# A change to a kernel

A Trainium2 kernel in raw Bass. Each change is traced through the code before it is run; then its result is given, and at the end why.

## The inputs

The reference program's inputs, by name, type and shape:

~~~text
L0_attn_x: float32 [4, 1024, 256]
L0_attn_Wz_f: float32 [256, 256]
L0_attn_bz_f: float32 [256]
L0_attn_Wh_f: float32 [256, 256]
L0_attn_bh_f: float32 [256]
L0_attn_Wz_b: float32 [256, 256]
L0_attn_bz_b: float32 [256]
L0_attn_Wh_b: float32 [256, 256]
L0_attn_bh_b: float32 [256]
L0_attn_W_out: float32 [512, 256]
L0_attn_b_out: float32 [256]
L0_ffn_wf: float32 [256, 256]
L0_ffn_uf: float32 [256, 256]
L0_ffn_bf: float32 [256]
L0_ffn_wi: float32 [256, 256]
L0_ffn_ui: float32 [256, 256]
L0_ffn_bi: float32 [256]
L0_ffn_wc: float32 [256, 256]
L0_ffn_uc: float32 [256, 256]
L0_ffn_bc: float32 [256]
L0_ffn_wo: float32 [256, 256]
L0_ffn_uo: float32 [256, 256]
L0_ffn_bo: float32 [256]
L0_ffn_in_c: float32 [256]
L0_c: float32 [4, 256]
L0_wmod: float32 [256, 1536]
L1_attn_Wq: float32 [256, 256]
L1_attn_Wk: float32 [256, 256]
L1_attn_Wv: float32 [256, 256]
L1_attn_lq1: float32 [8]
L1_attn_lq2: float32 [8]
L1_attn_lk1: float32 [8]
L1_attn_lk2: float32 [8]
L1_attn_Wo: float32 [256, 256]
L1_attn_bo: float32 [256]
L1_attn_ln1_g: float32 [256]
L1_attn_ln1_b: float32 [256]
L1_attn_ln2_g: float32 [256]
L1_attn_ln2_b: float32 [256]
L1_attn_W1: float32 [1024, 256]
L1_attn_b1: float32 [1024]
L1_attn_W2: float32 [256, 1024]
L1_attn_b2: float32 [256]
L1_ffn_w_red: float32 [256, 16]
L1_ffn_wg: float32 [8, 16]
L1_ffn_W1: float32 [8, 256, 512]
L1_ffn_b1: float32 [8, 512]
L1_ffn_W2: float32 [8, 512, 256]
L1_ffn_b2: float32 [8, 256]
L1_c: float32 [4, 256]
L1_wmod: float32 [256, 1536]
~~~

## The kernel

This version passes the check below. Parts that the changes do not touch are left out, as marked.

~~~python
from contextlib import ExitStack
import numpy as np
import concourse.bass as bass
from concourse import mybir
F32 = mybir.dt.float32
U32 = mybir.dt.uint32
I32 = mybir.dt.int32
ALU = mybir.AluOpType
ACT = mybir.ActivationFunctionType
AX = mybir.AxisListType
P = 128
B, S, DM = 4, 1024, 256
# ... lines 13 to 18 left out
EPS = 1e-5
LAMBDA_INIT = 0.8 - 0.6 * float(np.exp(-0.3 * 1.0))
# ... lines 21 to 30 left out
class Steps:
    def __init__(self, eng, sem, base=0):
        self.eng, self.sem, self.base, self.n = eng, sem, base, 0
    def did(self, ins):
        ins.then_inc(self.sem, 1)
        self.n += 1
        return self.base + self.n
    def then(self, ins):
        self.eng.wait_ge(self.sem, self.did(ins))
class Core:
# ... lines 41 to 46 left out
    def hold(self, eng, sem, value):
        eng.wait_ge(sem, value)
        eng.sem_inc(self.passed, 1)
    def sem(self, name):
        return self.ctx.enter_context(self.nc.semaphore(name))
# ... lines 52 to 56 left out
def gru_stats(c, dve, order, b):
    for t in range(TB):
        last = order.did(dve.bn_stats(c.gru_stats[:, t, :], x_tile(c, b, t)))
    c.hold(dve, order.sem, last)
# ... lines 61 to 63 left out
def gru_normalize(c, dve, b):
    dve.wait_ge(c.gru_rstd_ready, b + 1)
    for t in range(TB):
        last = dve.tensor_scalar(c.gru_xhat[:, t, :], x_tile(c, b, t), c.gru_mv[:, t, 0:1], c.gru_rs[:, t:t + 1],
                                 ALU.subtract, ALU.mult)
        if t % TJ == TJ - 1:
            last.then_inc(c.gru_xhat_ready, 1)
def gru_rstd(c, pool, b):
    c.hold(pool, c.gru_stats_ready, b + 1)
    pool.tensor_scalar(c.gru_ve[:], c.gru_mv[:, :, 1], EPS, None, ALU.add).then_inc(c.gru_pool_order, 1)
    pool.wait_ge(c.gru_pool_order, b + 1)
    pool.tensor_tensor(c.gru_rs[:], c.gru_ve[:], c.mhalf[:, 0:TB], ALU.pow).then_inc(c.gru_rstd_ready, 1)
def x_tile(c, b, t):
    return c.X[:, b * TJ + (t // TJ * TH + t % TJ), :]
def setup(c):
    nc, d = c.nc, c.d
    c.X = c.sb("X", [P, TILES, DM])
# ... lines 81 to 84 left out
    c.mhalf = c.sb("mhalf", [P, P])
# ... lines 86 to 101 left out
    with ExitStack() as own:
# ... lines 103 to 112 left out
        rows_stored, dve_order, ident_clear = c.sem("rows_stored"), c.sem("dve_order0"), c.sem("ident_clear")
        with nc.Block() as block:
            def load_x(eng, b, sem):
                for h in range(HALVES):
                    at = h * TH + b * TJ
                    eng.dma_start(c.X[:, at:at + TJ, :], d["x"][b, h * TJ * P:(h + 1) * TJ * P, :].rearrange(
                        "(t p) n -> p t n", p=P)).then_inc(sem, 16)
            @block.sync
            def _(sp):
# ... lines 122 to 128 left out
                sp.dma_start(c.wo[:, 4, :], r.broadcast_to([P, DM])).then_inc(c.gru_w_loaded, 16)
# ... lines 130 to 135 left out
                sp.dma_start(c.rows0[:], rows_dram[:, 0:2, :].unsqueeze(0).broadcast_to([P, B, 2, DM])
                             ).then_inc(c.rows_loaded, 16)
                sp.dma_start(c.rows1[:], rows_dram[:, 2:8, :].unsqueeze(0).broadcast_to([P, B, 6, DM])
                             ).then_inc(c.rows_loaded, 16)
            @block.gpsimd
            def _(pool):
                pool.memset(c.ones[:], 1.0)
                pool.memset(c.mhalf[:], -0.5)
# ... lines 144 to 171 left out
            def clamp_gate(dve, order, gate):
                order.then(dve.tensor_scalar(mag[:], gate, -1.0, None, ALU.mult))
                order.did(dve.scalar_tensor_tensor(mag[:], gate, 0.25, mag[:], ALU.max, ALU.max))
                order.then(dve.tensor_scalar(sgn[:], gate, 0.0, 2.0, ALU.is_ge, ALU.mult))
                order.then(dve.scalar_tensor_tensor(gate, sgn[:], 1.0, mag[:], ALU.subtract, ALU.mult)
                           )
            @block.vector
            def _(dve):
                order = Steps(dve, dve_order)
# ... lines 181 to 184 left out
                for q, name in enumerate(("bz_f", "bz_b")):
                    dve.tensor_scalar(c.nbz[:, q, :], c.cols[:, COL[name]:COL[name] + KD], -1.0, None, ALU.mult)
                dve.wait_ge(colp_ready, 1)
                for n, (l, j) in enumerate(COL_PARTS):
                    dve.tensor_scalar(c.modT[l][:, j * KD:(j + 1) * KD, :], colp[:, n], float(j in (1, 4)), None, ALU.add)
                for n in range(4):
                    dve.wait_ge(rowp_ready, n + 1)
                    order.then(dve.tensor_copy(rows[:, 2 * n:2 * n + 2, :],
# ... lines 193 to 195 left out
                for j in (3, 6):
                    dve.tensor_scalar(rows[:, j, :], rows[:, j, :], 1.0, None, ALU.add).then_inc(rows_ready, 1)
                clamp_gate(dve, order, rows[:, 4:8:3, :])
                dve.wait_ge(dve_order, order.n)
                dve.sem_inc(rows_ready, 1)
def gru(c):
    nc, d = c.nc, c.d
    c.phase = "gru_"
    with ExitStack() as own:
# ... lines 205 to 219 left out
        dve_order = c.sem("gru_dve_order")
# ... lines 221 to 224 left out
        with nc.Block() as block:
            @block.gpsimd
            def _(pool):
                pool.wait_ge(c.gru_w_loaded, 48)
                pool.wait_ge(c.rows_loaded, 32)
                def do_row(b, more):
# ... lines 231 to 234 left out
                    pool.tensor_tensor(wo_b[:], wo[:], ga.broadcast_to([P, 5, DM]), ALU.mult).then_inc(wo_ready, 1)
                batch_rows(pool, do_row)
            @block.scalar
            def _(act):
                def by_feature(b):
                    for n in range(4):
                        k, q = n // 2, n % 2
                        c.hold(act, tp_ready, b * 4 + n + 1)
# ... lines 243 to 309 left out
            def _(dve):
# ... lines 311 to 313 left out
                def do_row(b, more):
                    order = Steps(dve, dve_order, b * 16)
                    for u in range(4):
                        s = u % 2
                        dve.wait_ge(gates_ready, 4 + b * 16 + u * 4 + 4)
                        order.then(dve.scalar_tensor_tensor(SG[:, s, :], SG[:, s, :], 0.5, R[:, s, :], ALU.min, ALU.add))
                        order.then(dve.tensor_tensor(SG[:, s, :], SG[:, s, :], Z[:, s, :], ALU.mult))
# ... lines 321 to 323 left out
                        dve.tensor_tensor_scan(H[:, u, :], a, v, 0.0, ALU.mult, ALU.add).then_inc(scan_ready, 1)
# ... lines 325 to 329 left out
                    for n in range(4):
                        dve.wait_ge(op_ready, b * 4 + n + 1)
                        xs = c.X[:, bass.ds(b * TJ + (2 * n // TJ * TH + 2 * n % TJ), 2), :]
                        dve.tensor_tensor(xs, op[:, n % 2], xs, ALU.add).then_inc(op_free, 1)
                batch_rows(dve, do_row)
def ffn(c):
# ... lines 336 to 338 left out
    with ExitStack() as own:
# ... lines 340 to 360 left out
        dve_order, pool_order = c.sem("ffn_dve_order"), c.sem("ffn_pool_order")
        with nc.Block() as block:
            @block.sync
            def _(sp):
                sp.dma_start(bo[:], d["rows"][ROW["bo_ffn"]:ROW["bo_ffn"] + 1, :]).then_inc(w_loaded, 16)
                sp.wait_ge(zero_ready, 1)
                sp.dma_start(c.sorted_h.rearrange("(n p) m -> p n m", p=P),
                             zero[:].unsqueeze(1).broadcast_to([P, NT, DM])).then_inc(cleared, 16)
                sp.wait_ge(cleared, 16)
            @block.gpsimd
            def _(pool):
                pool.memset(zero[:], 0.0).then_inc(zero_ready, 1)
                def rstd(it):
                    c.hold(pool, stats_ready, it + 1)
                    pool.tensor_scalar(ve[:], mv[:, :, 1], EPS, None, ALU.add).then_inc(pool_order, 1)
                    pool.wait_ge(pool_order, it + 1)
                    pool.tensor_tensor(rs[:], ve[:], c.mhalf[:, 0:TJ], ALU.pow).then_inc(rstd_ready, 1)
                with pool.Fori(0, HALVES) as h:
# ... lines 379 to 381 left out
                    for n in range(8):
                        pool.wait_ge(tanh_ready, h * 8 + n + 1)
                        pool.tensor_tensor(Y[:, n % 2], Y[:, n % 2],
                                           c.rows0[:, n // 2, 1:2, :].broadcast_to([P, 2, DM]),
                                           ALU.mult).then_inc(scaled_ready, 1)
            @block.scalar
            def _(act):
                def evacuate(it, b):
                    for k in range(KD):
                        c.hold(act, tp_ready, it * 2 + k + 2)
# ... lines 392 to 461 left out
            def _(dve):
                def layernorm(it):
                    for t in range(TJ):
                        dve.bn_stats(stats[:, t, :], c.X[:, it * TJ + t, :]).then_inc(dve_order, 1)
                    c.hold(dve, dve_order, it * TJ + TJ)
# ... lines 467 to 471 left out
                    for t in range(TJ):
                        last = dve.tensor_scalar(xhat[:, t, :], c.X[:, it * TJ + t, :], mv[:, t, 0:1],
                                                 rs[:, t:t + 1], ALU.subtract, ALU.mult)
                    last.then_inc(xhat_ready, 1)
                def update(h, b, ch):
                    state = cT[:, :, ch * CH:(ch + 1) * CH]
                    dve.wait_ge(gates_ready, h * 2 * B + b * 2 + ch + 1)
                    dve.tensor_tensor(G[:, ch, 2], G[:, ch, 1], G[:, ch, 2], ALU.mult)
                    dve.tensor_tensor(state, G[:, ch, 0], state, ALU.mult).then_inc(c.updated, 1)
                    dve.wait_ge(c.updated, h * 2 * B + b * 2 + ch + 1)
                    dve.tensor_tensor(state, state, G[:, ch, 2], ALU.add).then_inc(c_ready, 1)
                dve.sem_inc(y_free, 2)
                with dve.Fori(0, HALVES) as h:
                    for ch in range(2):
                        dve.tensor_copy(cT[:, :, ch * CH:(ch + 1) * CH],
                                        c.cols[:, COL["in_c"]:COL["in_c"] + KD].unsqueeze(2).broadcast_to([P, KD, CH])
# ... lines 488 to 495 left out
                    for n in range(8):
                        xs = c.X[:, bass.ds(h * TH + 2 * n, 2), :]
                        dve.wait_ge(scaled_ready, h * 8 + n + 1)
                        dve.tensor_tensor(xs, xs, Y[:, n % 2], ALU.add).then_inc(y_free, 1)
H_, D_, DV = 16, 8, 16
NH = 2 * H_
GB = 16
G8 = P // GB
def attention_setup(c):
# ... lines 505 to 516 left out
    loaded, dve_order, exp_ready = c.sem("as_loaded"), c.sem("as_dve_order"), c.sem("as_exp_ready")
    c.credit = {n: c.sem("attn_" + n) for n in ("norm1_ready", "cp_ready")}
    with nc.Block() as block:
        @block.sync
        def _(sp):
# ... lines 522 to 528 left out
            sp.dma_start(lam_in[:].rearrange("p a b n -> p (a b n)"),
                         d["lam"].rearrange("a n -> (a n)").unsqueeze(0).broadcast_to([P, 4 * D_])).then_inc(loaded, 16)
            sp.wait_ge(loaded, 16 * 8)
        @block.scalar
        def _(act):
            act.wait_ge(dve_order, 2)
            act.activation(lam[:, 2:4], lam[:, 0:2], ACT.Exp).then_inc(exp_ready, 1)
        @block.vector
        def _(dve):
            order = Steps(dve, dve_order)
            dve.sem_inc(c.credit["norm1_ready"], 2)
            dve.sem_inc(c.credit["cp_ready"], 2)
            dve.wait_ge(loaded, 16 * 8)
            order.then(dve.tensor_tensor(lam_in[:, 0], lam_in[:, 0], lam_in[:, 1], ALU.mult))
            order.then(dve.tensor_reduce(lam[:, 0:2], lam_in[:, 0], AX.X, ALU.add))
            dve.wait_ge(exp_ready, 1)
            order.then(dve.scalar_tensor_tensor(lam[:, 0:1], lam[:, 3:4], LAMBDA_INIT, lam[:, 2:3],
                                                ALU.subtract, ALU.subtract))
            dve.tensor_scalar(c.combine[:, 1, :], c.combine[:, 1, :], lam[:, 0:1], None, ALU.mult)
def attention(c, h, own):
    nc = c.nc
    c.phase = "at_"
    AREA = TH * DM
    area0 = c.sb("area0", [P, AREA], ctx=own)
    area1 = c.sb("area1", [P, 2 * AREA], ctx=own)
    area2 = c.sb("area2", [P, 2 * AREA], ctx=own)
    tok = area0[:].rearrange("p (k t r g) -> p k t r g", k=KD, t=TJ, r=B)
    OT = area0[:].rearrange("p (a r g j) -> p a r g j", a=H_, r=4, g=GB)
    QK = area1[:].rearrange("p (n t d) -> p n t d", n=2 * NH, t=TH)
    VS = area1[:, 0:AREA].rearrange("p (u G n) -> p u G n", u=2, G=G8)
    VT = area1[:, AREA:].rearrange("p (g t d) -> p g t d", g=GB, t=TH)
    PN = area1[:, 0:AREA // 2].rearrange("p (s k n a) -> p s k n a", s=2, k=2, a=H_)
    attT = area1[:, AREA // 2:AREA * 3 // 4].rearrange("p (s t a) -> p s t a", s=2, t=TH)
    O = area1[:, AREA * 3 // 4:AREA].rearrange("p (s n) -> p s n", s=2)
    OK = area1[:, 0:AREA].rearrange("p (u G a d) -> p u G a d", u=2, G=G8, a=H_)
    QT = area2[:, 0:AREA].rearrange("p (g n) -> p g n", n=NH)
    KT = area2[:, AREA:].rearrange("p (g n) -> p g n", n=NH)
    oT = area2[:, 0:AREA].rearrange("p (k t r n g) -> p k t r n g", k=KD, t=4, r=4, g=2)
    SQ = area2[:, AREA:].rearrange("p (u n) -> p u n", u=2)
    stats = c.sb("stats", [P, 2, TJ, 6], ctx=own)
    mv = c.sb("mv", [P, 2, TJ, 2], ctx=own)
    ve = c.sb("ve", [P, 2, TJ], ctx=own)
    rs = c.sb("rs", [P, 2, TJ], ctx=own)
    xhat = area2[:, 0:TJ * DM].rearrange("p (t n) -> p t n", t=TJ)
    Kbd = c.sb("Kbd", [P, 2, G8, P], ctx=own)
    Qs = c.sb("Qs", [P, 2, G8, NH], ctx=own)
    Vbd = c.sb("Vbd", [P, 2, TH, P], ctx=own)
    T = c.sb("T", [P, 2, 4 * G8, NH], ctx=own)
    mx = c.sb("mx", [P, 2, 4 * G8], ctx=own)
    Z = c.sb("Z", [P, 2, 2, 4 * G8], ctx=own)
    ss = c.sb("ss", [P, 2, P], ctx=own)
    rr = c.sb("rr", [P, 2, P], ctx=own)
    work = c.ps("work", [P, 6, 512], ctx=own)
    tp = c.ps("tp", [P, KD, 512], ctx=own)
    SC = work[:, 0:4, 0:G8 * NH]
    CP = [work[:, 4, 0:4 * 64], tp[:, 0, 0:4 * 64]]
    PV = [work[:, 5], tp[:, 1]]
    QK0, HD0, V0, VT0, O0, F0, P0, JOBS = 0, 16, 32, 40, 48, 56, 64, 72
    by_act = [n < HD0 or (n % 2 == 0 and n < P0) for n in range(JOBS)]
    ACTS, DVES = sum(by_act), JOBS - sum(by_act)
    def emptied(n):
        return sum(1 for m in range(n + 1) if by_act[m] == by_act[n])
    sem = lambda n: c.sem("attn_" + n)
    stats_ready, rstd_ready = sem("stats_ready"), sem("rstd_ready")
    xn_ready, h1_ready, xhat_ready = sem("xn_ready"), sem("h1_ready"), sem("xhat_ready")
    tp_ready, hT_ready = sem("tp_ready"), sem("hT_ready")
    full, empty_a, empty_d = sem("bank_full"), sem("bank_empty_act"), sem("bank_empty_dve")
    kbd_ready, q_ready, vbd_ready = sem("kbd_ready"), sem("q_ready"), sem("vbd_ready")
    s_ready, s_free, t_ready, e_ready, rz_ready = sem("s_ready"), sem("s_free"), sem("t_ready"), sem("e_ready"), sem("rz_ready")
    norm0_ready, norm1_ready, cp_ready = sem("norm0_ready"), c.credit["norm1_ready"], c.credit["cp_ready"]
# ... lines 599 to 605 stand in the diff
        eng.wait_ge(*emptied_by(n, hh))
    def rounds(eng, do_round):
        with eng.Fori(0, GB // 2 - 1) as i2:
            for s in range(2):
                do_round(i2 * 2 + s, s, True)
        for s in range(2):
            do_round(GB - 2 + s, s, False)
    LN = [(0, 0), (0, 1), (1, 0), (0, 2), (1, 1), (0, 3), (1, 2), (1, 3)]
    with nc.Block() as block:
        def empty(n, copy):
            bank = work[:, n % 6, :]
            if n < V0:
                q, j = ((QT, n - HD0) if n < HD0 + 8 else (KT, n - HD0 - 8))
                return copy(q[:, :, 4 * j:4 * j + 4].rearrange("p g n -> p n g"),
                            bank.rearrange("p (n g) -> p n g", n=4))
            if n < VT0:
                u, G = (n - V0) // 4, 2 * ((n - V0) % 4)
                return copy(VS[:, u, G:G + 2, :], bank.rearrange("p (G n) -> p G n", G=2))
            if n < O0:
                u, d0 = (n - VT0) // 4, 4 * ((n - VT0) % 4)
                v = bank.rearrange("p (d r g j) -> p d r g j", d=4, r=2, g=GB)
                for r in range(2):
                    at = 8 * u + 4 * r
                    last = copy(VT[:, :, at:at + 4, d0:d0 + 4].rearrange("p g j d -> p d g j"), v[:, :, r])
                return last
            if n < F0:
                u, a = (n - O0) // 4, 4 * ((n - O0) % 4)
                return copy(OK[:, u, :, a:a + 4, :].rearrange("p G a d -> p a G d"),
                            bank.rearrange("p (a G d) -> p a G d", a=4, G=G8))
            u, k, g2 = (n - F0) // 4, (n - F0) // 2 % 2, (n - F0) % 2
            return copy(oT[:, k, :, 2 * u:2 * u + 2, :, g2], bank.rearrange("p (t r n) -> p t r n", t=4, r=2))
        @block.gpsimd
        def _(pool):
            order = Steps(pool, pool_order, h * 16)
            def rstd(n):
                kind, b = LN[n]
                c.hold(pool, stats_ready, h * 8 + n + 1)
                order.then(pool.tensor_scalar(ve[:, kind], mv[:, kind, :, 1], EPS, None, ALU.add))
                pool.tensor_tensor(rs[:, kind], ve[:, kind], c.mhalf[:, 0:TJ], ALU.pow).then_inc(rstd_ready, 1)
            def affine(b):
                part = c.H1[:, b * TJ:(b + 1) * TJ, :]
                pool.wait_ge(xn_ready, h * B + b + 1)
                order.then(pool.tensor_tensor(part, part, c.rows1[:, b, 1:2, :].broadcast_to([P, TJ, DM]), ALU.mult))
                pool.tensor_tensor(part, part, c.rows1[:, b, 0:1, :].broadcast_to([P, TJ, DM]),
                                   ALU.add).then_inc(h1_ready, 1)
            rstd(0)
            affine(0)
            rstd(1)
            affine(1)
            rstd(2)
            rstd(3)
            affine(2)
            rstd(4)
            rstd(5)
            affine(3)
            rstd(6)
            rstd(7)
            def spread_v(i, s):
                pool.tensor_tensor(Vbd[:, s].rearrange("p t (G d) -> p t G d", d=DV),
                                   VT[:, bass.ds(i, 1), :, :].rearrange("p g t d -> p (g t) d").unsqueeze(2).broadcast_to([P, TH, G8, DV]),
                                   c.maskV[:].unsqueeze(1).unsqueeze(3).broadcast_to([P, TH, G8, DV]),
                                   ALU.mult).then_inc(vbd_ready, 1)
            emptied_wait(pool, O0 - 2, h)
            c.hold(pool, *emptied_by(O0 - 1, h))
            pool.memset(attT, 0.0).then_inc(padded, 1)
            for i in range(2):
                spread_v(i, i)
            def normalize(i, s):
                pool.wait_ge(rz_ready, h * GB + i + 1)
                pool.wait_ge(cp_ready, h * GB + i + 1)
                pool.tensor_tensor(PN[:, s, 1], T[:, s, :, H_:NH],
                                   Z[:, s, 1, :].unsqueeze(2).broadcast_to([P, 4 * G8, H_]),
                                   ALU.mult).then_inc(norm1_ready, 1)
            def do_round(i, s, more):
                if more or s == 0:
                    normalize(i + 1, 1 - s)
                if more:
                    pool.wait_ge(pv_ready, h * GB + i + 1)
# ... lines 684 to 695 stand in the diff
                for k in range(KD):
                    act.wait_ge(tp_ready, h * 2 * B + 2 * b + k + 1)
                    g, o = COL["ln1_g"] + k, COL["ln1_b"] + k
                    act.activation(tok[:, k, :, b, :], tp[:, k, :].rearrange("p (t g) -> p t g", t=TJ), ACT.Identity,
                                   bias=c.cols[:, o:o + 1], scale=c.cols[:, g:g + 1]).then_inc(hT_ready, 1)
            def copy(out, in_):
                return act.copy(out, in_)
            for b in range(B):
                to_hT(b)
                for t in range(TJ):
                    n = QK0 + b * TJ + t
                    act.wait_ge(full, h * JOBS + n + 1)
                    copy(QK[:, :, n, :], work[:, n % 6, :].rearrange("p (n d) -> p n d", d=D_)).then_inc(empty_a, 1)
            for n in range(HD0, O0):
                if by_act[n]:
                    act.wait_ge(full, h * JOBS + n + 1)
                    empty(n, copy).then_inc(empty_a, 1)
            def take_q(i, s):
                c.hold(act, empty_d, h * DVES + emptied(V0 - 1))
                copy(Qs[:, s], QT[:, bass.ds(i * G8, G8), :]).then_inc(q_ready, 1)
            for i in range(2):
                take_q(i, i)
            def exponent(i, s):
                act.wait_ge(t_ready, h * GB + i + 1)
                act.activation(T[:, s], T[:, s], ACT.Exp).then_inc(e_ready, 1)
            def take_att(i, s):
                act.wait_ge(cp_ready, h * GB + i + 3)
                copy(attT[:, s, :, 0:H_], CP[s].rearrange("p (t a) -> p t a", a=H_)).then_inc(att_ready, 1)
            def do_round(i, s, more):
                if more:
                    c.hold(act, s_ready, h * GB + i + 1)
                    take_q(i + 2, s)
                if more or s == 0:
                    exponent(i + 1, 1 - s)
                act.wait_ge(pv_ready, h * GB + i + 1)
                copy(O[:, s], PV[s]).then_inc(o_copied, 1)
                if more or s == 0:
                    take_att(i + 1, 1 - s)
                c.hold(act, o_turned, h * GB + i + 1)
                copy(OT[:, :, :, bass.ds(i, 1), :].rearrange("p a r g j -> p (r g) j a"),
                     PV[s].rearrange("p (r j a) -> p r j a", r=4, j=4)[:, :, :, 0:H_]).then_inc(o_ready, 1)
            exponent(0, 0)
            act.wait_ge(padded, h + 1)
            take_att(0, 0)
            rounds(act, do_round)
            for u in range(2):
                for n in range(O0 + 4 * u, O0 + 4 * u + 4):
                    if by_act[n]:
                        act.wait_ge(full, h * JOBS + n + 1)
                        empty(n, copy).then_inc(empty_a, 1)
# ... lines 746 to 751 stand in the diff
                    empty(n, copy).then_inc(empty_a, 1)
        @block.tensor
        def _(pe):
            def bank_free(n):
                if n >= 6:
                    emptied_wait(pe, n - 6, h)
            for b in range(B):
                pe.wait_ge(xhat_ready, h * B + b + 1)
                if b:
                    pe.wait_ge(hT_ready, h * 2 * B + 2 * b)
                for k in range(KD):
                    for t in range(TJ):
                        last = pe.transpose(tp[:, k, t * P:(t + 1) * P], xhat[:, t, k * P:(k + 1) * P], c.ident[:])
                    last.then_inc(tp_ready, 1)
                pe.wait_ge(hT_ready, h * 2 * B + 2 * b + 2)
                for t in range(TJ):
                    n = QK0 + b * TJ + t
                    bank_free(n)
                    for k in range(KD):
                        last = pe.matmul(work[:, n % 6, :], tok[:, k, t, b, :], c.w_qk[:, k, :],
                                         start=(k == 0), stop=(k == KD - 1))
                    last.then_inc(full, 1)
            emptied_wait(pe, HD0 - 1, h)
            for n in range(HD0, V0):
                bank_free(n)
                for q in range(4):
                    hd = 4 * (n - HD0) + q
                    last = pe.transpose(work[:, n % 6, q * P:(q + 1) * P], QK[:, hd].rearrange("p t d -> p (t d)"), c.ident[:])
                last.then_inc(full, 1)
            eight = tok.rearrange("p k t (u r) (n g) -> p k t u (r n) g", u=2, g=2)
            for n in range(V0, VT0):
                u, G = (n - V0) // 4, 2 * ((n - V0) % 4)
                bank_free(n)
                for q in range(2):
                    for k in range(KD):
                        last = pe.matmul(work[:, n % 6, q * DM:(q + 1) * DM], eight[:, k, (G + q) % 4, u, :, (G + q) // 4],
                                         c.w_v[:, k, :], start=(k == 0), stop=(k == KD - 1))
                last.then_inc(full, 1)
            for n in range(VT0, O0):
                u, d0 = (n - VT0) // 4, 4 * ((n - VT0) % 4)
                if n in (VT0, VT0 + 4):
                    emptied_wait(pe, V0 + 4 * u + 2, h)
                    emptied_wait(pe, V0 + 4 * u + 3, h)
                bank_free(n)
                v = VS[:, u].rearrange("p G (n d) -> p (G n) d", d=DV)
                for q in range(4):
                    last = pe.transpose(work[:, n % 6, q * P:(q + 1) * P], v[:, :, d0 + q], c.ident[:])
                last.then_inc(full, 1)
            emptied_wait(pe, O0 - 2, h)
            emptied_wait(pe, O0 - 1, h)
            def scores(i, s):
                pe.wait_ge(kbd_ready, h * GB + i + 1)
                c.hold(pe, q_ready, h * GB + i + 1)
                for g in range(G8):
                    for q in range(4):
                        rows = slice(32 * q, 32 * q + 32)
                        j, g2 = g // 2, g % 2
                        last = pe.matmul(SC[NH * j:NH * (j + 1), q, g2 * P:(g2 + 1) * P], Qs[rows, s, g, :],
                                         Kbd[rows, s, g, :], start=True, stop=True)
                last.then_inc(s_ready, 1)
            def combine(i, s):
                pe.wait_ge(norm0_ready, h * GB + i + 1)
                pe.wait_ge(norm1_ready, h * GB + i + 3)
# ... lines 815 to 822 left out
            def do_round(i, s, more):
                pe.wait_ge(vbd_ready, h * GB + i + 1)
                pe.wait_ge(att_ready, h * GB + i + 1)
# ... lines 826 to 830 left out
                if more:
                    pe.wait_ge(s_free, h * GB + i + 2)
# ... lines 833 to 835 left out
                pe.wait_ge(o_copied, h * GB + i + 1)
# ... lines 837 to 840 left out
            pe.wait_ge(s_free, h * GB + 1)
# ... lines 842 to 844 left out
            pe.wait_ge(o_ready, h * GB + GB)
# ... lines 846 to 853 left out
            for n in range(F0, P0):
                u, k, G = (n - F0) // 4, (n - F0) // 2 % 2, 4 * ((n - F0) % 2)
                bank_free(n)
                pe.wait_ge(ok_ready, h * 2 + u + 1)
# ... lines 858 to 873 left out
                    last = pe.matmul(work[:, n % 6, q * DM:(q + 1) * DM], c.ones[:], c.bo1[:], start=False, stop=True)
                last.then_inc(full, 1)
        @block.vector
        def _(dve):
            order = Steps(dve, dve_order, h * (8 + 2 * GB))
            def layernorm(n):
                kind, b = LN[n]
                if kind == 1:
                    dve.wait_ge(h1_ready, h * B + b + 1)
                src = [c.X[:, h * TH + (b * TJ + t), :] if kind == 0 else c.H1[:, b * TJ + t, :] for t in range(TJ)]
                for t in range(TJ):
                    last = dve.bn_stats(stats[:, kind, t, :], src[t])
                c.hold(dve, dve_order, order.did(last))
                for t in range(TJ):
                    last = dve.bn_aggr(mv[:, kind, t, :], stats[:, kind, t, :])
                last.then_inc(stats_ready, 1)
                dve.wait_ge(rstd_ready, h * 8 + n + 1)
                if kind == 1 and b:
                    dve.wait_ge(tp_ready, h * 2 * B + 2 * b)
                for t in range(TJ):
                    dst = c.H1[:, b * TJ + t, :] if kind == 0 else xhat[:, t, :]
                    last = dve.tensor_scalar(dst, src[t], mv[:, kind, t, 0:1], rs[:, kind, t:t + 1],
                                             ALU.subtract, ALU.mult)
                last.then_inc(xn_ready if kind == 0 else xhat_ready, 1)
            for n in range(8):
                layernorm(n)
            for n in range(HD0, O0):
                if not by_act[n]:
                    dve.wait_ge(full, h * JOBS + n + 1)
                    empty(n, dve.tensor_copy).then_inc(empty_d, 1)
            def spread_k(i, s):
                dve.tensor_tensor(Kbd[:, s].rearrange("p g (t n) -> p g t n", t=4),
                                  KT[:, bass.ds(i * G8, G8), :].unsqueeze(2).broadcast_to([P, G8, 4, NH]),
                                  c.maskK[:].unsqueeze(1).unsqueeze(3).broadcast_to([P, G8, 4, NH]),
                                  ALU.mult).then_inc(kbd_ready, 1)
            emptied_wait(dve, V0 - 2, h)
            for i in range(2):
                spread_k(i, i)
            def do_round(i, s, more):
                flat = T[:, s].rearrange("p (r g) n -> p r (g n)", r=4)
                at = h * (8 + 2 * GB) + 8 + 2 * i
                dve.wait_ge(s_ready, h * GB + i + 1)
                dve.wait_ge(norm1_ready, h * GB + i + 1)
                dve.tensor_scalar(flat, SC, 0.0, -FMAX, ALU.min, ALU.max).then_inc(dve_order, 1)
                dve.wait_ge(dve_order, at + 1)
                dve.scalar_tensor_tensor(flat, SC, 0.0, flat, ALU.max, ALU.add).then_inc(s_free, 1)
                dve.wait_ge(s_free, h * GB + i + 1)
                dve.tensor_reduce(mx[:, s], T[:, s], AX.X, ALU.max).then_inc(dve_order, 1)
                dve.wait_ge(dve_order, at + 2)
                dve.tensor_scalar(mx[:, s], mx[:, s], FMAX, None, ALU.min).then_inc(c.clamped, 1)
                dve.wait_ge(c.clamped, h * GB + i + 1)
                dve.scalar_tensor_tensor(T[:, s], T[:, s], FMAX, mx[:, s].unsqueeze(2).broadcast_to([P, 4 * G8, NH]),
                                         ALU.min, ALU.subtract).then_inc(t_ready, 1)
                if more:
                    spread_k(i + 2, s)
                dve.wait_ge(e_ready, h * GB + i + 1)
                dve.tensor_reduce(Z[:, s, 0], T[:, s], AX.X, ALU.add).then_inc(c.summed, 1)
                dve.wait_ge(c.summed, h * GB + i + 1)
                dve.reciprocal(Z[:, s, 1], Z[:, s, 0]).then_inc(rz_ready, 1)
                dve.wait_ge(rz_ready, h * GB + i + 1)
                dve.wait_ge(cp_ready, h * GB + i + 1)
                dve.tensor_tensor(PN[:, s, 0], T[:, s, :, 0:H_],
# ... lines 936 to 953 stand in the diff
                    empty(n, dve.tensor_copy).then_inc(empty_d, 1)
            for n in range(P0, JOBS):
                m = 2 * (n - P0)
                dve.wait_ge(full, h * JOBS + n + 1)
                dve.tensor_tensor(c.H1[:, m:m + 2, :], c.H1[:, m:m + 2, :],
                                  work[:, n % 6, :].rearrange("p (q n) -> p q n", q=2), ALU.add).then_inc(empty_d, 1)
FF = 1024
def mlp(c, h, own):
    nc, d = c.nc, c.d
    c.phase = "ml_"
    MF = FF // P
    w1 = c.sb("w1", [P, KD, FF], ctx=own)
    w2 = c.sb("w2", [P, MF, DM], ctx=own)
    b2 = c.sb("b2", [1, DM], ctx=own)
    stats = c.sb("stats", [P, TJ, 6], ctx=own)
    mv = c.sb("mv", [P, TJ, 2], ctx=own)
    ve = c.sb("ve", [P, TJ], ctx=own)
    rs = c.sb("rs", [P, TJ], ctx=own)
    xhat = c.sb("xhat", [P, 2, TJ, DM], ctx=own)
    hT = c.sb("hT", [P, 2, KD, TJ * P], ctx=own)
    rT = c.sb("rT", [P, 2, MF, TJ * P], ctx=own)
    tp = c.ps("tp", [P, KD, 512], ctx=own)
    f1 = c.ps("f1", [P, 4, 512], ctx=own)
    f2 = c.ps("f2", [P, 2, 2, DM], ctx=own)
    sem = lambda n: c.sem("mlp_" + n)
    w_loaded, stats_ready, rstd_ready, xhat_ready = sem("w_loaded"), sem("stats"), sem("rstd"), sem("xhat")
    tp_ready, hT_ready, f1_ready, rT_ready = sem("tp"), sem("hT"), sem("f1"), sem("rT")
    f2_ready, f2_free = sem("f2"), sem("f2_free")
    dve_order, pool_order, sum_order = sem("dve_order"), sem("pool_order"), sem("sum_order")
    with nc.Block() as block:
        @block.sync
        def _(sp):
            sp.dma_start(w1[:], d["w1"].rearrange("(k p) n -> p k n", p=P)).then_inc(w_loaded, 16)
            sp.dma_start(w2[:], d["w2"].rearrange("(k p) n -> p k n", p=P)).then_inc(w_loaded, 16)
            sp.dma_start(b2[:], d["rows"][ROW["b2_attn"]:ROW["b2_attn"] + 1, :]).then_inc(w_loaded, 16)
        @block.gpsimd
        def _(pool):
            for b in range(B):
                c.hold(pool, stats_ready, h * B + b + 1)
                pool.tensor_scalar(ve[:], mv[:, :, 1], EPS, None, ALU.add).then_inc(pool_order, 1)
                pool.wait_ge(pool_order, h * B + b + 1)
                pool.tensor_tensor(rs[:], ve[:], c.mhalf[:, 0:TJ], ALU.pow).then_inc(rstd_ready, 1)
        @block.scalar
        def _(act):
            for b in range(B):
                for k in range(KD):
                    act.wait_ge(tp_ready, h * 2 * B + 2 * b + k + 1)
                    g, o = COL["ln2_g"] + k, COL["ln2_b"] + k
                    act.activation(hT[:, b % 2, k, :], tp[:, k, :], ACT.Identity,
                                   bias=c.cols[:, o:o + 1], scale=c.cols[:, g:g + 1]).then_inc(hT_ready, 1)
                if b >= 2:
                    act.wait_ge(f2_ready, h * 2 * B + 2 * (b - 1))
                for m in range(MF):
                    act.wait_ge(f1_ready, h * B * MF + b * MF + m + 1)
                    col = COL["b1"] + m
                    act.activation(rT[:, b % 2, m, :], f1[:, m % 4, :], ACT.Relu,
                                   bias=c.cols[:, col:col + 1]).then_inc(rT_ready, 1)
        @block.tensor
        def _(pe):
            def up(b):
                pe.wait_ge(xhat_ready, h * B + b + 1)
# ... lines 1015 to 1047 left out
        def _(dve):
            def layernorm(b):
                for t in range(TJ):
                    last = dve.bn_stats(stats[:, t, :], c.H1[:, b * TJ + t, :])
                last.then_inc(dve_order, 1)
                c.hold(dve, dve_order, h * B + b + 1)
# ... lines 1054 to 1059 left out
                for t in range(TJ):
                    last = dve.tensor_scalar(xhat[:, b % 2, t, :], c.H1[:, b * TJ + t, :], mv[:, t, 0:1],
                                             rs[:, t:t + 1], ALU.subtract, ALU.mult)
# ... lines 1063 to 1065 left out
            for b in range(B):
                if b + 2 < B:
                    layernorm(b + 2)
                for n in range(2):
                    m = 2 * b + n
                    y = c.H1[:, 2 * m:2 * m + 2, :]
                    xs = c.X[:, bass.ds(h * TH + 2 * m, 2), :]
                    dve.wait_ge(f2_ready, h * 2 * B + m + 1)
                    dve.tensor_tensor(y, y, f2[:, n], ALU.add).then_inc(f2_free, 1)
                    dve.wait_ge(f2_free, h * 2 * B + m + 1)
                    dve.tensor_tensor(y, y, c.rows1[:, b, 2:3, :].broadcast_to([P, 2, DM]), ALU.mult
                                      ).then_inc(sum_order, 1)
                    dve.wait_ge(sum_order, h * 2 * B + m + 1)
                    dve.tensor_tensor(xs, xs, y, ALU.add)
E_, HM, GR = 8, 512, 16
NT = TILES + E_ - 1
def moe(c, out):
# ... lines 1083 to 1086 left out
    sem = lambda n: c.sem("moe_" + n)
    with ExitStack() as own:
# ... lines 1089 to 1097 left out
        with ExitStack() as st:
# ... lines 1099 to 1133 left out
            dve_order, pool_order, sent = sem("dve_order"), sem("pool_order"), sem("sent")
# ... lines 1135 to 1138 left out
            with nc.Block() as block:
                @block.sync
                def _(sp):
# ... lines 1142 to 1146 left out
                    sp.dma_start(b1[:].rearrange("p e n -> p (e n)"), d["moe_b1"].rearrange("e n -> (e n)").unsqueeze(0)
                                 .broadcast_to([P, E_ * HM])).then_inc(w_loaded, 16)
                    sp.dma_start(b2[:].rearrange("p e n -> p (e n)"), d["moe_b2"].rearrange("e n -> (e n)").unsqueeze(0)
                                 .broadcast_to([P, E_ * DM])).then_inc(w_loaded, 16)
                @block.gpsimd
                def _(pool):
                    pool.memset(full1[:], 1.0).then_inc(const_ready, 1)
                    pool.memset(upper[:], 1.0).then_inc(pool_order, 1)
# ... lines 1155 to 1158 left out
                    pool.wait_ge(pool_order, 1)
                    pool.affine_select(out=upper[:], in_=upper[:], compare_op=ALU.is_gt, fill=0.0,
                                       base=0, pattern=[[1, P]], channel_multiplier=-1).then_inc(const_ready, 1)
                    def rstd(q, s):
                        c.hold(pool, stats_ready, q + 1)
                        pool.tensor_scalar(ve[:, s], mv[:, s, :, 1], EPS, None, ALU.add).then_inc(pool_order, 1)
                        pool.wait_ge(pool_order, q + 2)
                        pool.tensor_tensor(rs[:, s], ve[:, s], c.mhalf[:, 0:TJ], ALU.pow).then_inc(rstd_ready, 1)
                    with pool.Fori(0, HALVES) as hh:
                        rstd(hh * B, 0)
                        for b in range(B):
# ... lines 1170 to 1172 left out
                            c.hold(pool, xhat_ready, hh * B + b + 1)
                            pool.tensor_tensor(rows, xhat[:, b % 2], c.rows1[:, b, 4:5, :].broadcast_to([P, TJ, DM]),
                                               ALU.mult).then_inc(rows_scaled, 1)
                            c.hold(pool, rows_scaled, hh * B + b + 3)
                            pool.tensor_tensor(rows, rows, c.rows1[:, b, 3:4, :].broadcast_to([P, TJ, DM]),
                                               ALU.add).then_inc(rows_ready, 1)
# ... lines 1179 to 1185 left out
                def _(act):
                    act.wait_ge(norm_ready, 1)
                    act.activation(wsq[:], np_[0:GR, 0:E_], ACT.Sqrt).then_inc(sqrt_ready, 1)
# ... lines 1189 to 1235 left out
                def _(dve):
                    order = Steps(dve, dve_order)
                    dve.wait_ge(r_loaded, 32)
                    dve.tensor_tensor(wsq[:], wgT[:], wgT[:], ALU.mult).then_inc(wsq_ready, 1)
                    dve.wait_ge(sqrt_ready, 1)
                    order.then(dve.tensor_scalar(wsq[:], wsq[:], 1e-4, None, ALU.max))
                    order.then(dve.reciprocal(wsq[:], wsq[:]))
                    dve.tensor_tensor(wgT[:], wgT[:], wsq[:], ALU.mult).then_inc(wg_ready, 1)
                    dve.sem_inc(lp_free, 1)
                    dve.sem_inc(rows_scaled, 2)
                    def layernorm(q, s):
                        for t in range(TJ):
                            last = dve.bn_stats(stats[:, s, t, :], c.X[:, q * TJ + t, :])
                        last.then_inc(ln_order, 1)
                        c.hold(dve, ln_order, q + 1)
# ... lines 1251 to 1255 left out
                        for t in range(TJ):
                            last = dve.tensor_scalar(xhat[:, s, t, :], c.X[:, q * TJ + t, :],
                                                     mv[:, s, t, 0:1], rs[:, s, t:t + 1], ALU.subtract, ALU.mult)
# ... lines 1259 to 1269 left out
                    def over_e(x):
                        return x.unsqueeze(2).broadcast_to([P, TILES, E_])
                    def over_t(x):
                        return x.unsqueeze(1).broadcast_to([P, TILES, E_])
                    order.then(dve.tensor_reduce(mx[:], L[:], AX.X, ALU.max))
                    dve.tensor_tensor(W[:], L[:], over_e(mx[:]), ALU.subtract).then_inc(m_ready, 1)
                    order.then(dve.tensor_tensor(L[:], L[:], over_e(mx[:]), ALU.is_equal))
                    order.then(dve.scalar_tensor_tensor(L[:], L[:], -float(E_), over_t(iota[:]), ALU.mult, ALU.add))
                    order.then(dve.tensor_reduce(mx[:], L[:], AX.X, ALU.min))
                    dve.tensor_tensor(O[:], L[:], over_e(mx[:]), ALU.is_equal).then_inc(o_ready, 1)
                    dve.wait_ge(exp_ready, 1)
                    order.then(dve.tensor_reduce(tmp[:], W[:], AX.X, ALU.add))
                    order.then(dve.reciprocal(score[:], tmp[:]))
                    dve.wait_ge(count_ready, 1)
                    order.then(dve.tensor_copy(W[:], tot[:, 0:TILES * E_].rearrange("p (t e) -> p t e", e=E_)))
                    dve.wait_ge(o_ready, 1)
                    for e in range(E_):
                        order.did(dve.tensor_tensor_scan(L[:, :, e], full1[:, 0:TILES], W[:, :, e], 0.0,
                                                           ALU.mult, ALU.add))
                    dve.wait_ge(dve_order, order.n)
                    order.then(dve.tensor_scalar(cnt[:, 0, :], L[:, TILES - 1, :], float(P - 1), None, ALU.add))
                    order.then(dve.tensor_tensor(L[:], L[:], W[:], ALU.subtract))
                    order.then(dve.tensor_tensor(L[:], L[:], pre[:, 0:TILES * E_].rearrange("p (t e) -> p t e", e=E_),
                                                 ALU.add))
                    order.then(dve.tensor_copy(cnt_i[:], cnt[:, 0, :]))
                    order.then(dve.tensor_scalar(cnt_i[:], cnt_i[:], 7, None, ALU.arith_shift_right))
                    order.then(dve.tensor_copy(cnt[:, 1, :], cnt_i[:]))
                    order.then(dve.tensor_tensor_scan(cnt[:, 2, :], full1[:, 0:E_], cnt[:, 1, :], 0.0, ALU.mult, ALU.add))
                    order.then(dve.tensor_tensor(cnt[:, 3, :], cnt[:, 2, :], cnt[:, 1, :], ALU.subtract))
                    order.then(dve.scalar_tensor_tensor(L[:], over_t(cnt[:, 3, :]), float(P), L[:], ALU.mult, ALU.add))
                    order.then(dve.tensor_tensor(L[:], L[:], O[:], ALU.mult))
                    order.then(dve.tensor_reduce(tmp[:], L[:], AX.X, ALU.add))
                    dve.tensor_copy(pos[:], tmp[:]).then_inc(pos_ready, 1)
                    order.then(dve.tensor_tensor(ends[:], cnt[:, 2, :].unsqueeze(1).broadcast_to([P, NT, E_]),
                                                 tile_no[:].unsqueeze(2).broadcast_to([P, NT, E_]), ALU.is_le))
                    order.then(dve.tensor_reduce(tile_no[:], ends[:], AX.X, ALU.add))
                    order.then(dve.tensor_scalar(tile_no[:], tile_no[:], float(E_ - 1), None, ALU.min))
                    dve.tensor_copy(expert[:], tile_no[0:1, :])
        with ExitStack() as st:
# ... lines 1309 to 1328 left out
            with nc.Block() as block:
# ... lines 1330 to 1401 left out
                def _(dve):
# ... lines 1403 to 1408 left out
                    def add_b1(n, j):
                        e = expert_of(n)
                        dve.wait_ge(up_ready, n + 1)
                        dve.tensor_tensor(a[:, j % 2, :], up[:, j % 2, :], b1[:, bass.ds(e, 1), :].rearrange(
                            "p o n -> p (o n)"), ALU.add).then_inc(up_free, 1)
                    def do_tile(n, turn, j):
# ... lines 1415 to 1419 left out
                        dve.tensor_tensor(ys[:, j % 3, :], dn[:, j % 2, 0:DM], b2[:, bass.ds(e, 1), :].rearrange(
                            "p o n -> p (o n)"), ALU.add).then_inc(ys_ready, 1)
                    add_b1(0, 0)
                    tiles(dve, do_tile)
        with ExitStack() as st:
# ... lines 1425 to 1427 left out
            with nc.Block() as block:
# ... lines 1429 to 1437 left out
                def _(dve):
                    for t in range(TILES):
                        b = t % TH // TJ
                        dve.wait_ge(taken[t % 8], 16 * (t // 8) + 16)
                        dve.scalar_tensor_tensor(y[:, t % 8, :], y[:, t % 8, :], score[:, t:t + 1], c.rows1[:, b, 5, :],
                                                 ALU.mult, ALU.mult).then_inc(gated, 1)
                        dve.wait_ge(gated, t + 1)
                        dve.tensor_tensor(c.X[:, t, :], c.X[:, t, :], y[:, t % 8, :], ALU.add).then_inc(x_ready, 1)
                @block.sync
                def _(sp):
                    for h in range(HALVES):
                        for b in range(B):
                            at = h * TH + b * TJ
                            sp.wait_ge(x_ready, at + TJ)
                            sp.dma_start(out[b, h * TJ * P:(h + 1) * TJ * P, :].rearrange("(t p) n -> p t n", p=P),
                                         c.X[:, at:at + TJ, :]).then_inc(stored, 16)
# ... lines 1454 to 1523 left out
~~~

## The check

Each version is built for the chip and then run in the instruction-level simulator with its race detector on. The run must end, and the outputs must be finite and agree with the reference within bounds. A version can fail by a data race, a semaphore race, a deadlock, NaN or inf, wrong values, a read of memory that it has not written, or a refusal by the build. The simulator fills memory that was never written with NaN and refuses most reads of bytes that still belong to an earlier tile.

## Change 1, to the kernel above

~~~diff
--- before.py
+++ after.py
@@ -599,7 +599,7 @@
     att_ready, pv_ready, o_ready = sem("att_ready"), sem("pv_ready"), sem("o_ready")
     padded, o_copied, o_turned = sem("padded"), sem("o_copied"), sem("o_turned")
     sq_ready, ss_ready, rr_ready, ok_ready = sem("sq_ready"), sem("ss_ready"), sem("rr_ready"), sem("ok_ready")
-    dve_order, pool_order = sem("dve_order"), sem("pool_order")
+    dve_order, pool_order, tail_order = sem("dve_order"), sem("pool_order"), sem("tail_order")
     def emptied_by(n, hh):
         return (empty_a, hh * ACTS + emptied(n)) if by_act[n] else (empty_d, hh * DVES + emptied(n))
     def emptied_wait(eng, n, hh):
@@ -684,12 +684,6 @@
                     spread_v(i + 2, s)
             normalize(0, 0)
             rounds(pool, do_round)
-            pool.wait_ge(norm1_ready, h * GB + GB + 2)
-            for u in range(2):
-                c.hold(pool, ss_ready, h * 2 + u + 1)
-                order.then(pool.tensor_scalar(ss[:, u], ss[:, u], 1.0 / DV, EPS, ALU.mult, ALU.add))
-                c.hold(pool, pool_order, order.did(pool.tensor_tensor(rr[:, u], ss[:, u], c.mhalf[:], ALU.pow)))
-                pool.tensor_scalar(rr[:, u], rr[:, u], 1.0 - LAMBDA_INIT, 0.0, ALU.mult, ALU.add).then_inc(rr_ready, 1)
         @block.scalar
         def _(act):
             def to_hT(b):
@@ -746,6 +740,8 @@
                 emptied_wait(act, O0 + 4 * u + 2, h)
                 emptied_wait(act, O0 + 4 * u + 3, h)
                 act.activation(SQ[:, u], OK[:, u].rearrange("p G a d -> p (G a d)"), ACT.Square).then_inc(sq_ready, 1)
+                act.wait_ge(ss_ready, h * 2 + u + 1)
+                act.activation(rr[:, u], ss[:, u], ACT.Sqrt).then_inc(rr_ready, 1)
             for n in range(F0, P0):
                 if by_act[n]:
                     act.wait_ge(full, h * JOBS + n + 1)
@@ -936,18 +932,20 @@
                                   Z[:, s, 1, :].unsqueeze(2).broadcast_to([P, 4 * G8, H_]),
                                   ALU.mult).then_inc(norm0_ready, 1)
             rounds(dve, do_round)
+            tail = Steps(dve, tail_order, h * 4)
             for u in range(2):
                 for n in range(O0 + 4 * u, O0 + 4 * u + 4):
                     if not by_act[n]:
                         dve.wait_ge(full, h * JOBS + n + 1)
                         empty(n, dve.tensor_copy).then_inc(empty_d, 1)
                 dve.wait_ge(sq_ready, h * 2 + u + 1)
-                dve.tensor_reduce(ss[:, u], SQ[:, u].rearrange("p (n d) -> p n d", d=DV), AX.X,
-                                  ALU.add).then_inc(ss_ready, 1)
-            for u in range(2):
+                tail.then(dve.tensor_reduce(ss[:, u], SQ[:, u].rearrange("p (n d) -> p n d", d=DV), AX.X, ALU.add))
+                dve.tensor_scalar(ss[:, u], ss[:, u], 1.0 / DV, EPS, ALU.mult, ALU.add).then_inc(ss_ready, 1)
                 dve.wait_ge(rr_ready, h * 2 + u + 1)
+                tail.then(dve.reciprocal(rr[:, u], rr[:, u]))
                 o = OK[:, u].rearrange("p G a d -> p (G a) d")
-                dve.tensor_tensor(o, o, rr[:, u].unsqueeze(2).broadcast_to([P, P, DV]), ALU.mult).then_inc(ok_ready, 1)
+                dve.scalar_tensor_tensor(o, o, 1.0 - LAMBDA_INIT, rr[:, u].unsqueeze(2).broadcast_to([P, P, DV]),
+                                         ALU.mult, ALU.mult).then_inc(ok_ready, 1)
             for n in range(F0, P0):
                 if not by_act[n]:
                     dve.wait_ge(full, h * JOBS + n + 1)
~~~

### Trace

1. Inventory, in diff order.
- Hunk 1: new semaphore `tail_order` beside `dve_order`, `pool_order`.
- Hunk 2: the GpSimd tail is removed: the waits on `norm1_ready` (h*GB+GB+2), `ss_ready`, `pool_order`; two order increments per u; the writes of `ss`, `rr`; the increment of `rr_ready`.
- Hunk 3: after `Square` the ScalarE stream waits `ss_ready` and writes `rr[:, u]` with `ACT.Sqrt`, incrementing `rr_ready`.
- Hunk 4: VectorE makes `Steps(dve, tail_order, h * 4)`. The two u loops merge: reduce, scale and EPS in place on `ss`, wait `rr_ready`, reciprocal in place on `rr`, `scalar_tensor_tensor` on OK with 1.0 - LAMBDA_INIT.

2. New semaphore count. `Steps.did` increments by 1 and returns base + n. Per u, `tail.then` is called twice (reduce, reciprocal), so four per half. Half 0 waits 1, 2, 3, 4; half 1 has base 4 and waits 5 to 8. The constant `h * 4` matches.

3. Arithmetic. Before: (sum/DV + EPS) to the power in `mhalf`, which is -0.5, then times 1 - LAMBDA_INIT. After: 1/sqrt(sum/DV + EPS), with the factor 1.0 - LAMBDA_INIT multiplied into OK. The formulas agree. The input of Sqrt is positive because EPS is added. The Trainium skill's page "ScalarE: Activation LUTs" recommends a Sqrt together with a VectorE reciprocal in place of Rsqrt, and warns that sqrt has a loose budget; its measured error on [1,2) was 58 ULP. That is about 1e-5 relative at most, small, though the bounds are not printed.

4. Same-engine hazards on VectorE. Does the in-place `tensor_scalar` on `ss[:, u]` see the finished reduce? `tail.then(dve.tensor_reduce(ss[:, u], ...))` waits for its completion. The reciprocal reads `rr` after `dve.wait_ge(rr_ready, h * 2 + u + 1)`, and the last multiply follows the wait inside the second `tail.then`. The Trainium skill's VectorE page says that DRAIN does not make such a read safe; here semaphores do.

5. ScalarE hazards. `act.wait_ge(ss_ready, h * 2 + u + 1)`: values 1, 2 in half 0 and 3, 4 in half 1, one increment per u, on the `tensor_scalar`, not on the reduce. So Sqrt reads the scaled `ss`. `rr` is written by Sqrt before anything reads it. Rewriting `ss[:, u]` in half 1 comes after VectorE's wait on half 0's `rr_ready`, incremented by the Sqrt that read it. Rewriting `rr[:, u]` in half 1 needs half 0's multiply finished: ScalarE waits `ss_ready` 3, posted by VectorE late in half 1, after waits on later work of that queue. The PE wait on `ok_ready` also precedes the end of half 0's output jobs.

6. OK in place. For u = 0, OK[:, 0] is written by jobs 48 to 51: even jobs by ScalarE, odd ones by VectorE. `emptied_wait(act, O0 + 4*u + 2, h)` and `+ 3` cover jobs 50 and 51 and, through cumulative counts, 48 and 49. Square reads and posts `sq_ready`; VectorE waits it before reduce and multiply. Moving the u = 0 multiply ahead of jobs 53 and 55 touches OK[:, 0] while those touch OK[:, 1]: disjoint.

7. Can the merged loop cycle in half 0? VectorE now stays at `rr_ready` 1 before it empties 53 and 55. ScalarE needs jobs 48, 50 full, then 49, 51 emptied, then `ss_ready` 1. VectorE empties 49 and 51 first, and posts `ss_ready` after `sq_ready` 1. None of that needs job 53. PE jobs 52 to 55 need banks of 46 to 49, all emptied by then. For u = 1, ScalarE waits for job 55's emptying, which VectorE does after `rr_ready` 1, already posted. No cycle.

8. The removed `norm1_ready` wait. The printed `combine` waits h*GB+i+3 on PE; GpSimd has nothing after the last `normalize` in this block that reads PN. The `ss_ready` waiter has moved to ScalarE. No remaining printed reader loses its order in half 0. The removed holds also drop increments of `c.passed`, whose readers are not printed.

9. The removed order increments. GpSimd still has `order = Steps(pool, pool_order, h * 16)`. Counting the passing code per half: `rstd` has one `order.then`, called eight times, giving 8; `affine` has one, called four times, giving 4; the tail had `order.then` and `order.did` for each of two u, giving 4. Sum 16, equal to the base stride. After the change the tail gives 0, so the sum is 12. The GpSimd block of attention is fully visible, and neither `normalize` nor `spread_v` nor the memset increments `pool_order`.

10. Does the semaphore persist across halves? `c.credit` semaphores are made once in `attention_setup`, and every wait has the form h*count + k, such as `h * 8 + n + 1` on `stats_ready`. In passing code these are consistent only if counts accumulate over h; `h * 16` matched the 16 exactly. The outer loop is not printed, but `HALVES` and `h * TH` indexing of X need h = 1.

11. Half 0: base 0; waits go 1 to 12 and each is met. Half 1: `rstd(0)` holds on `stats_ready` 9, which VectorE posts after its first aggregate. Then `order.then(pool.tensor_scalar(ve...))` takes `pool_order` from 12 to 13 and waits for 16 + 1 = 17. The only further increments stand behind this wait on the same queue. GpSimd never issues the `pow`, so `rstd_ready` stays at 8; VectorE waits `rstd_ready` at h*8+0+1 = 9 in `layernorm(0)`; no `xhat_ready` follows for PE.

12. Remaining places. Operands are legal: Sqrt from SBUF to SBUF, `scalar_tensor_tensor` with one immediate and two SBUF tensors beginning at partition 0. One more semaphore is added; the total is not visible.

13. Weighing. The new tail on ScalarE and VectorE is ordered and its values agree. The certain fault is the stale base `h * 16` against 12 increments: on every schedule the second half stops at GpSimd's first order wait, 13 against 17. Nothing printed in half 0 fails before it. The forecast is a hang.

Verdict before the run: it deadlocks (chance of passing: 3 in 100).

### Result

The version deadlocked.

~~~text
DeadlockException: Deadlock detected!
simulate(): machine quiescent with 27 timeline(s) still parked — deadlock:
  core 0 I-1944: parked on SemWait { wait: SyncWait { sync_type: semaphore, id: 181, ant_name: Some("attn_pool_order"), wait_mode: sem_ge_reg, wait_value: None, wait_reg: Some("Pool_tmp_1941") }, receive_overhead_ns: 35 }
  core 0 I-2126: parked on SemWait { wait: SyncWait { sync_type: semaphore, id: 156, ant_name: Some("attn_tp_ready"), wait_mode: sem_ge_reg, wait_value: None, wait_reg: Some("Activation_tmp_2123") }, receive_overhead_ns: 8 }
  core 0 I-2482: parked on SemWait { wait: SyncWait { sync_type: semaphore, id: 155, ant_name: Some("attn_xhat_ready"), wait_mode: sem_ge_reg, wait_value: None, wait_reg: Some("PE_tmp_2479") }, receive_overhead_ns: 29 }
[cut]
~~~

## Trying a fix

Steps 9 and 11 found this: the Pool wait on `attn_pool_order`, instruction I-1944, is the stale base `h * 16`, against 12 increments per half. A repair must supply the matching stride; `h * 12` does so without restoring GpSimd work. VectorE's printed stride `8 + 2 * GB` still matches.

~~~diff
--- before.py
+++ after.py
@@ -637,5 +637,5 @@
         @block.gpsimd
         def _(pool):
-            order = Steps(pool, pool_order, h * 16)
+            order = Steps(pool, pool_order, h * 12)
             def rstd(n):
                 kind, b = LN[n]
~~~

Half 1 now waits for 13 when 12 increments stand and the next brings 13, so `rstd(0)` goes on, `rstd_ready` reaches 9 and the waits of VectorE, PE and ScalarE follow. No semaphore or tile is added. What remains is that the hang hid half 1's tail: a race over the reused `ss` and `rr`, or a value error from `ACT.Sqrt`, could still show. The handshakes through `ss_ready` and `rr_ready` make the race unlikely, and the positive input and small measured error of step 3 the value error. Chance of passing: 88 in 100.

The patched version passed the check.

The pass confirms that the stale base caused the hang and that half 1's tail, first reached here, holds in the simulator; the patched version was not run on a chip. The patch cures the fault: the order wait stays in force with the right count, nothing is given up, and the new tail on ScalarE and VectorE stays whole.

## Why change 1 failed

The rule comes from the code: `Steps.did` returns `self.base + self.n`, so the base must equal the increments that earlier trips have posted. Before the change the removed tail's four increments brought the 12 of `rstd` and `affine` up to the stride of 16. On a chip the wait would hang too, since nothing else raises that semaphore; the Trainium skill's page "Debugging Trainium Hangs" lists unsatisfiable semaphore waits as a cause.

The trace in hindsight. The forecast was right, and by the real cause. Step 9 decided it and step 11 carried it into half 1; recounted, both hold.

Step 10 rested on the left-out outer loop for semaphores that persist over h; the pass of the patched version supports it. The same pass settles, for the simulator only, the doubts about Sqrt accuracy (step 3), the merged loop (step 7), the removed `norm1_ready` wait and dropped `c.passed` increments (step 8), and the semaphore total (step 12).

To carry over. When a change adds, removes or moves increments of a counting semaphore, recount the increments per loop trip and compare the sum with the stride in the base of every remaining wait, such as `h * 16`, and trace the second trip, since the first has base 0 and hides the error.
